# A change to a kernel

A Trainium2 kernel in raw Bass. Each change is traced through the code before it is run; then its result is given, and at the end why.

## The inputs

The reference program's inputs, by name, type and shape:

~~~text
x: float32 [128, 32, 512]
cond_128: float32 [128, 128]
L0_cond_W0: float32 [128, 128]
L0_cond_b0: float32 [128]
L0_cond_W1: float32 [128, 128]
L0_cond_b1: float32 [128]
L0_cond_W2: float32 [128, 8]
L0_cond_b2: float32 [8]
L0_cond_weight: float32 [8, 32, 32, 1]
L0_cond_bias_k: float32 [8, 32]
L0_ffn_W_base: float32 [512, 512]
L0_ffn_b_base: float32 [512]
L0_ffn_W_router: float32 [8, 512]
L0_ffn_b_router: float32 [8]
L0_ffn_lora_A: float32 [8, 512, 16]
L0_ffn_lora_B: float32 [8, 16, 512]
~~~

## The kernel

This version passes the check below.

~~~python
from contextlib import ExitStack
import concourse.bass as bass
from concourse import mybir
F32 = mybir.dt.float32
F32R = mybir.dt.float32r
U16 = mybir.dt.uint16
ALU = mybir.AluOpType
ACT = mybir.ActivationFunctionType
AX_X = mybir.AxisListType.X
LEAST = -3.4028235e38
P = 128
CH = 32
SPT = P // CH
E = 8
def adaln_ffn_program(nc: bass.Bass, x, cond, wk, proj, b_row, lora_b, consts, out):
    TOK, D = x.shape
    TILES = TOK // P
    C = D // P
    B = TOK // CH
    TERMS, GROUPS = 4, 3
    ROWS = CH * GROUPS
    K = CH // TERMS
    assert wk.shape[0] == ROWS
    HALF = (proj.shape[1] // C - P) // 2
    ER = lora_b.shape[0]
    R = ER // E
    BH, HH, EH = D // 2, ER // 2, E // 2
    assert HALF == BH + HH + EH and ER == P
    OG = P // CH
    NG = CH // OG
    EARLY = 8
    AHEAD = 6
    LAST = TILES - 1
    FIRST_TRANSPOSE_AT, TRANSPOSE_AT, LORA_AT, LATE_LORA_AT = 16, 12, 20, 18
    LATE = range(TILES - 4)
    BY_DMA = range(1, TILES - 4)
    SMALL = HALF - BH
    QUARTER = HALF // 2
    SIDE = QUARTER - SMALL
    BUFS = 3
    ctx = ExitStack()
    with ctx:
        def sb(name, shape, dt=F32):
            return ctx.enter_context(nc.sbuf_tensor(name, shape, dt))
        def sem(name):
            return ctx.enter_context(nc.semaphore(name))
        xs = sb("xs", [P, TILES + 1, D])
        mixm = sb("mixm", [P, TILES, P])
        agg_late = sb("agg_late", [P, NG, B - SPT * EARLY])
        y_hi = sb("y_hi", [P, 2, C, P], F32R)
        y_lo = sb("y_lo", [P, 2, C, P], F32R)
        proj_raw = sb("proj_raw", [P, C, 2 * HALF + P])
        proj_sum = sb("proj_sum", [P, 2, HALF])
        proj_sum_b = sb("proj_sum_b", [P, 2, HALF])
        v0 = sb("v0", [P, 2, HALF])
        proj_hi = sb("proj_hi", [P, C, 2, HALF], F32R)
        proj_lo = sb("proj_lo", [P, C, 2, HALF], F32R)
        lb_raw = sb("lb_raw", [P, D])
        lb_hi = sb("lb_hi", [P, 2 * D], F32R)
        lb_lo = sb("lb_lo", [P, 2 * D], F32R)
        csum_all = sb("csum", [P, 2 * (HALF + SMALL)])
        ones = sb("ones", [P, P])
        ones8 = sb("ones8", [P, E])
        b_base = sb("b_base", [P, D])
        ab_row = sb("ab_row", [P, 2, D])
        warm = sb("warm", [P, 1])
        cond_sb = sb("cond_sb", [P, cond.shape[1]])
        const_sb = sb("const_sb", [P, consts.shape[1]])
        wk_raw = sb("wk_raw", [ROWS, wk.shape[1]])
        wk_signed = sb("wk_signed", [ROWS, wk.shape[1]], F32R)
        wk_terms = sb("wk_terms", [ROWS, wk.shape[1]], F32R)
        h0 = sb("h0", [P, B])
        h1 = sb("h1", [P, B])
        lg = sb("lg", [B, K])
        nmx = sb("nmx", [B, 1])
        esum = sb("esum", [B, 1])
        rsum = sb("rsum", [B, 1])
        att = sb("att", [B, 2 * GROUPS, 2, K], F32R)
        attT = sb("attT", [ROWS, B], F32R)
        abias = sb("abias", [P, TILES, 1])
        zb = sb("zb", [P, TILES, E])
        tau = sb("tau", [P, 2])
        hb = sb("hb", [P, 2, ER])
        g = sb("g", [P, 2, ER])
        g_parts = sb("g_parts", [P, 2, 2, ER], U16)
        gT_parts = sb("gT_parts", [P, 2, 2, P], U16)
        gT = sb("gT", [P, 2, P])
        gT_hi = sb("gT_hi", [P, 2, P], F32R)
        gT_lo = sb("gT_lo", [P, 2, P], F32R)
        at = 0
        def columns(n, tile):
            nonlocal at
            at += n
            return tile[:, at - n:at]
        embT, w0, b0, w1, w2, b2, b_router, b1, sign, is_lo = (columns(n, cond_sb) for n in (B, P, 1, P, K, K, E, 1, 1, 1))
        FIRST = B + P + 1
        at = 0
        ident, inv_k = (columns(n, const_sb) for n in (P, E))
        ps_y_all = ctx.enter_context(nc.psum_tensor("ps_y", [P, 2, 512], F32))
        ps_o_all = ctx.enter_context(nc.psum_tensor("ps_o", [P, 2 * BUFS, 512], F32))
        ps_o_flat = ps_o_all[:, :, :].rearrange("p b n -> p (b n)")
        def ps_y(p):
            return ps_y_all[:, p, :].rearrange("p (c n) -> p c n", c=C)
        def ps_out(t):
            b = 2 * (t % BUFS)
            return ps_o_all[:, b:b + 2, :]
        def ps_half(t, h):
            return ps_out(t)[:, h, SMALL * (1 - h):SMALL * (1 - h) + HALF]
        def ps_base(t):
            return ps_out(t)[:, :, SMALL:HALF]
        def ps_small(t):
            b = 2 * (t % BUFS) * 512 + HALF
            return ps_o_flat[:, b:b + 2 * (512 - HALF)].rearrange("p (h n) -> p h n", h=2)[:, :, 0:SMALL]
        def ps_gT(t):
            return ps_out(t)[:, 1, HALF:HALF + P]
        csum_base = csum_all[:, :].rearrange("p (h n) -> p h n", h=2)[:, :, 0:BH]
        csum_small = csum_all[:, BH:BH + 2 * SMALL].rearrange("p (h n) -> p h n", h=2)
        def raw(c):
            return proj_raw[:, c, 0:2 * HALF].rearrange("p (h n) -> p h n", h=2)
        def route_scratch(bank, first):
            return [bank[:, first + n * E:first + (n + 1) * E] for n in range(5)]
        ps_mid_last, ps_outer_last = ps_out(LAST)[:, 0, 0:HALF], ps_out(LAST)[:, 1, 0:HALF]
        ps_small_last = ps_mid_last[:, SIDE:SIDE + 2 * SMALL].rearrange("p (h n) -> p h n", h=2)
        ps_mid_base = ps_out(LAST)[:, 0, 0:2 * (HALF - SIDE)].rearrange("p (h n) -> p h n", h=2)[:, :, 0:SIDE]
        ps_outer_base = ps_outer_last.rearrange("p (h n) -> p h n", h=2)
        ps_gT_last = ps_y_all[:, LAST % 2, 256:256 + P]
        ps_scratch_last = ps_out(LAST)[:, 0, :]
        def mid(row):
            return row[:, QUARTER:QUARTER + 2 * SIDE].rearrange("p (h n) -> p h n", h=2)
        def outer(row):
            return row[:, 0:2 * (D - QUARTER)].rearrange("p (h n) -> p h n", h=2)[:, :, 0:QUARTER]
        ps_h0, ps_h1, ps_lg = ps_y_all[:, 0, 0:B], ps_y_all[:, 1, 0:B], ps_y_all[:, 0, 128:128 + K]
        ps_ex = ps_y_all[:, 0, 136:136 + K]
        ps_attT, ps_abias = ps_y_all[0:ROWS, 1, 128:128 + B], ps_y_all[:, 0, 256:256 + B]
        ps_warm = ps_o_all[:, 3, 0:2 * P]
        ps_csum = ps_o_all[:, 2:4, 0:HALF]
        ps_csum_base = ps_o_flat[:, 2 * 512:2 * 512 + 2 * (512 + SMALL)].rearrange("p (h n) -> p h n", h=2)[:, :, 0:BH]
        ps_csum_small = ps_o_flat[:, 2 * 512 + BH:3 * 512 + BH].rearrange("p (h n) -> p h n", h=2)[:, :, 0:SMALL]
        ps_agg = ps_o_all[:, 4:6, :].rearrange("p c (g b) -> p (c g) b", b=B)
        cond_in, mlp_in, wk_in = sem("cond_in"), sem("mlp_in"), sem("wk_in")
        b_row_in, const_in, lb_in = sem("b_row_in"), sem("const_in"), sem("lb_in")
        proj_in = [sem(f"proj_in{c}") for c in range(C)]
        x_in = [sem(f"x_in{t}") for t in range(TILES)]
        warm_set, warmed, stored, ones_set, ones8_set = (sem(n) for n in ("warm_set", "warmed", "stored", "ones_set", "ones8_set"))
        h0_mm, h0_done, h1_mm, h1_done, lg_mm = (sem(n) for n in ("h0_mm", "h0_done", "h1_mm", "h1_done", "lg_mm"))
        soft, exp_done, att_done = sem("soft"), sem("exp_done"), sem("att_done")
        att_mm, attT_done, abias_mm, abias_done = (sem(n) for n in ("att_mm", "attT_done", "abias_mm", "abias_done"))
        agg_mm, mixm_zeroed, mixm_act, mixm_dve = (sem(n) for n in ("agg_mm", "mixm_zeroed", "mixm_act", "mixm_dve"))
        agg_act, agg_dve = sem("agg_act"), sem("agg_dve")
        proj_hi_done = [sem(f"proj_hi_done{c}") for c in range(C)]
        csum_mm, wk_split = sem("csum_mm"), sem("wk_split")
        csum_small_done, csum_base_done = sem("csum_small_done"), sem("csum_base_done")
        proj_added, proj_added_b, proj_sum_done = sem("proj_added"), sem("proj_added_b"), sem("proj_sum_done")
        v0_mm, v0_done = sem("v0_mm"), sem("v0_done")
        proj_lo_done = [sem(f"proj_lo_done{c}") for c in range(C)]
        lb_hi_done, lb_lo_done = sem("lb_hi_done"), sem("lb_lo_done")
        zb_part, zb_done = sem("zb_part"), sem("zb_done")
        x_ab_done, x_sum_done, ab_row_done = sem("x_ab_done"), sem("x_sum_done"), sem("ab_row_done")
        y_mm, y_hi_done, y_lo_done = sem("y_mm"), sem("y_hi_done"), sem("y_lo_done")
        proj_mm, g_done, gT_mm, gT_hi_done, gT_lo_done = (sem(n) for n in ("proj_mm", "g_done", "gT_mm", "gT_hi_done", "gT_lo_done"))
        parted, gT_in, joined = sem("parted"), sem("gT_in"), sem("joined")
        z_done, zs_done, cs_done, tau_done, wgt_done = (sem(n) for n in ("z_done", "zs_done", "cs_done", "tau_done", "wgt_done"))
        out_mm, out_done = sem("out_mm"), sem("out_done")
        half_mm, half_done = sem("half_mm"), sem("half_done")
        mid_mm, mid_done, outer_mm, outer_done = (sem(n) for n in ("mid_mm", "mid_done", "outer_mm", "outer_done"))
        def late_mix(copy, j, s):
            q = slice(CH * s, CH * s + CH)
            return copy(mixm[q, EARLY:TILES, q].rearrange("p t (g j) -> p j t g", j=OG)[:, j],
                        agg_late[CH * j:CH * j + CH].rearrange("p g (t s) -> p s t g", s=SPT)[:, s])
        x_t = x.rearrange("(t p) d -> t p d", p=P)
        out_t = out.rearrange("(t p) d -> t p d", p=P)
        block = ctx.enter_context(nc.Block())
        @block.sync
        def _(sp):
            def load(t):
                sp.dma_start(xs[:, t, :], x_t[t]).then_inc(x_in[t], 16)
            def store(t):
                sp.wait_ge(out_done, t + 1)
                sp.dma_start(out_t[t], xs[:, t, :]).then_inc(stored, 16)
            w = proj.shape[1] // C
            def load_proj(c):
                sp.dma_start(proj_raw[:, c, :], proj[:, c * w:(c + 1) * w]).then_inc(proj_in[c], 16)
            sp.dma_start(cond_sb[:, 0:FIRST], cond[:, 0:FIRST]).then_inc(cond_in, 16)
            load_proj(0)
            sp.dma_start(wk_raw[:, :], wk).then_inc(wk_in, 16)
            load_proj(1)
            sp.dma_start(const_sb[:, :], consts).then_inc(const_in, 16)
            load_proj(2)
            load_proj(3)
            load(1)
            load(2)
            sp.dma_start(lb_raw[:, :], lora_b).then_inc(lb_in, 16)
            load(0)
            sp.dma_start(b_base[:, :], b_row.broadcast_to([P, D])).then_inc(b_row_in, 16)
            for t in range(3, AHEAD):
                load(t)
            for t in range(LAST - 1):
                if t + AHEAD < TILES:
                    load(t + AHEAD)
                store(t)
            xs_last = xs[:, LAST:TILES + 1, :].rearrange("p t d -> p (t d)")
            sp.wait_ge(mid_done, 1)
            sp.dma_start(mid(out_t[LAST]), mid(xs_last)).then_inc(stored, 16)
            row = out_t[LAST].rearrange("p (h n) -> p h n", h=2)
            sp.wait_ge(outer_done, 1)
            sp.dma_start(row[:, 0, 0:QUARTER], outer(xs_last)[:, 0]).then_inc(stored, 16)
            sp.wait_ge(half_done, 1)
            sp.dma_start(out_t[LAST - 1][:, 0:BH], xs[:, LAST - 1, 0:BH]).then_inc(stored, 16)
            sp.wait_ge(stored, 16 * (TILES + 3))
        @block.gpsimd
        def _(pool):
            nc.gpsimd.memset(warm[:, :], 0.0).then_inc(warm_set, 1)
            nc.gpsimd.memset(ones[:, :], 1.0).then_inc(ones_set, 1)
            nc.gpsimd.memset(ones8[:, :], 1.0).then_inc(ones8_set, 1)
            nc.gpsimd.memset(mixm[:, 0:EARLY, :], 0.0).then_inc(mixm_zeroed, 1)
            nc.gpsimd.memset(mixm[:, EARLY:TILES, :], 0.0).then_inc(mixm_zeroed, 1)
            def residual(t):
                if t == 0:
                    pool.wait_ge(x_in[0], 16)
                else:
                    pool.wait_ge(y_mm, t)
                pool.wait_ge(ab_row_done, t + 1)
                nc.gpsimd.tensor_tensor(xs[:, t, :], xs[:, t, :], ab_row[:, t % 2, :], ALU.add).then_inc(x_ab_done, 1)
                pool.wait_ge(b_row_in, 16)
                pool.wait_ge(x_ab_done, t + 1)
                nc.gpsimd.tensor_tensor(xs[:, t, :], xs[:, t, :], b_base[:, :], ALU.add).then_inc(x_sum_done, 1)
            def lo_proj(c):
                pool.wait_ge(proj_hi_done[c], 1)
                nc.gpsimd.tensor_tensor(proj_lo[:, c, :, :], raw(c), proj_hi[:, c, :, :].bitcast(F32),
                                        ALU.subtract).then_inc(proj_lo_done[c], 1)
            pool.wait_ge(wk_split, 2)
            pool.wait_ge(proj_in[0], 16)
            pool.wait_ge(proj_in[1], 16)
            nc.gpsimd.tensor_tensor(proj_sum[:, :, :], raw(0), raw(1), ALU.add).then_inc(proj_added, 1)
            pool.wait_ge(proj_added, 1)
            pool.wait_ge(proj_added_b, 1)
            for h in range(2):
                nc.gpsimd.tensor_tensor(proj_sum[:, h, :], proj_sum[:, h, :], proj_sum_b[:, h, :],
                                        ALU.add).then_inc(proj_sum_done, 1)
            def router_bias(tiles, done):
                n = len(range(TILES)[tiles])
                for h in range(2):
                    zh = zb[:, tiles, EH * h:EH * h + EH]
                    nc.gpsimd.tensor_tensor(zh, abias[:, tiles, :].broadcast_to([P, n, EH]),
                                            csum_small[:, h, HH:SMALL].unsqueeze(1).broadcast_to([P, n, EH]),
                                            ALU.mult).then_inc(zb_part, 1)
                pool.wait_ge(zb_part, 2 * done)
                nc.gpsimd.tensor_tensor(zb[:, tiles, :], zb[:, tiles, :], b_router.unsqueeze(1).broadcast_to([P, n, E]),
                                        ALU.add).then_inc(zb_done, 1)
            lo_proj(1)
            lo_proj(2)
            pool.wait_ge(abias_done, SPT)
            pool.wait_ge(csum_small_done, 1)
            pool.wait_ge(mlp_in, 16)
            router_bias(slice(0, EARLY), 1)
            lo_proj(3)
            residual(0)
            residual(1)
            router_bias(slice(EARLY, TILES), 2)
            for t in range(2, TILES):
                residual(t)
        @block.scalar
        def _(act):
            def hi_y(t):
                act.wait_ge(y_mm, t)
                nc.scalar.copy(y_hi[:, t % 2, :, :], ps_y(t % 2)).then_inc(y_hi_done, 1)
            def hi_proj(c):
                act.wait_ge(proj_in[c], 16)
                nc.scalar.copy(proj_hi[:, c, :, :], raw(c)).then_inc(proj_hi_done[c], 1)
            def scale_csum(t):
                if t >= 2:
                    act.wait_ge(x_ab_done, t - 1)
                nc.scalar.activation(ab_row[:, t % 2, :].rearrange("p (h n) -> p h n", h=2), csum_base,
                                     ACT.Copy, scale=abias[:, t, :]).then_inc(ab_row_done, 1)
            def hi_gT(t, ps, count):
                act.wait_ge(gT_mm, count if t < BY_DMA[0] else count - len(BY_DMA))
                nc.scalar.copy(gT_hi[:, t % 2, :], ps).then_inc(gT_hi_done, 1)
            def part_g(t):
                p, n = t % 2, t - BY_DMA[0] + 1
                act.wait_ge(g_done, t + 1)
                nc.scalar.copy(g_parts[:, p, :, :], g[:, p, :].bitcast(U16).rearrange("p (n h) -> p h n", h=2)).then_inc(parted, 1)
                act.wait_ge(parted, n)
                act.dma_start_transpose(gT_parts[:, p, :, :], g_parts[:, p, :, :].rearrange("p h n -> p (h n)")).then_inc(gT_in, 16)
            def join_g(t):
                p, n = t % 2, t - BY_DMA[0] + 1
                act.wait_ge(gT_in, 16 * n)
                nc.scalar.copy(gT[:, p, :].bitcast(U16).rearrange("p (n h) -> p h n", h=2), gT_parts[:, p, :, :]).then_inc(joined, 1)
                act.wait_ge(joined, n)
                nc.scalar.copy(gT_hi[:, p, :], gT[:, p, :]).then_inc(gT_hi_done, 1)
            def lay_out_mix(tiles, pairs):
                for j, s in pairs:
                    q = slice(CH * s, CH * s + CH)
                    cp = nc.scalar.copy(mixm[q, tiles, q].rearrange("p t (g j) -> p j t g", j=OG)[:, j],
                                        ps_agg[CH * j:CH * j + CH].rearrange("p g (t s) -> p s t g", s=SPT)[:, s, tiles])
                return cp
            act.dma_start(cond_sb[:, FIRST:], cond[:, FIRST:]).then_inc(mlp_in, 16)
            act.wait_ge(warm_set, 1)
            nc.scalar.activation(warm[:, :], warm[:, :], ACT.Gelu).then_inc(warmed, 1)
            act.wait_ge(cond_in, 16)
            act.wait_ge(h0_mm, 1)
            nc.scalar.activation(h0[:, :], ps_h0, ACT.Gelu, bias=b0).then_inc(h0_done, 1)
            act.wait_ge(mlp_in, 16)
            act.wait_ge(h1_mm, 1)
            nc.scalar.activation(h1[:, :], ps_h1, ACT.Gelu, bias=b1).then_inc(h1_done, 1)
            act.wait_ge(warmed, 1)
            nc.scalar.activation(warm[:, :], warm[:, :], ACT.Exp).then_inc(warmed, 1)
            act.wait_ge(soft, 2)
            nc.scalar.activation(ps_ex, lg[:, :], ACT.Exp, bias=nmx[:, :],
                                 accum_out=esum[:, :]).then_inc(exp_done, 1)
            for c in range(1, C - 1):
                hi_proj(c)
            quadrants = [(j, s) for j in range(OG // 2) for s in range(SPT)]
            act.wait_ge(agg_mm, 1)
            act.wait_ge(mixm_zeroed, 1)
            lay_out_mix(slice(0, EARLY), quadrants).then_inc(mixm_act, 1)
            for h in range(2):
                act.wait_ge(v0_mm, h + 1)
                nc.scalar.copy(v0[:, h, :], ps_out(0)[:, h, 0:HALF]).then_inc(v0_done, 1)
            hi_proj(C - 1)
            hi_y(1)
            act.wait_ge(csum_small_done, 1)
            nc.scalar.copy(csum_base, ps_csum_base).then_inc(csum_base_done, 1)
            act.wait_ge(abias_done, SPT)
            act.wait_ge(csum_base_done, 1)
            scale_csum(0)
            act.wait_ge(lb_in, 16)
            nc.scalar.copy(lb_hi[:, 0:D], lb_raw[:, :]).then_inc(lb_hi_done, 1)
            hi_y(2)
            late = slice(0, P // 2)
            nc.scalar.copy(agg_late[late], ps_agg[late, :, SPT * EARLY:]).then_inc(agg_act, 1)
            hi_gT(0, ps_gT(0), 1)
            scale_csum(1)
            act.wait_ge(mixm_zeroed, 2)
            act.wait_ge(agg_act, 1)
            for t in range(1, LAST - 1):
                hi_y(t + 2)
                if t - 1 in BY_DMA:
                    join_g(t - 1)
                if t in BY_DMA:
                    part_g(t)
                scale_csum(t + 1)
                if t not in BY_DMA:
                    hi_gT(t, ps_gT(t), t + 1)
                if t <= 4:
                    for j, s in quadrants[2 * t - 2:2 * t]:
                        cp = late_mix(nc.scalar.copy, j, s)
                    if t == 4:
                        cp.then_inc(mixm_act, 1)
            scale_csum(LAST)
            hi_gT(LAST, ps_gT_last, LAST)
            hi_gT(LAST - 1, ps_gT(LAST - 1), TILES)
            row = out_t[LAST].rearrange("p (h n) -> p h n", h=2)
            xs_last = xs[:, LAST:TILES + 1, :].rearrange("p t d -> p (t d)")
            act.wait_ge(outer_done, 1)
            act.dma_start(row[:, 1, BH - QUARTER:BH], outer(xs_last)[:, 1]).then_inc(stored, 16)
            act.wait_ge(half_done, 2)
            act.dma_start(out_t[LAST - 1][:, BH:D], xs[:, LAST - 1, BH:D]).then_inc(stored, 16)
        @block.vector
        def _(dve):
            def lo_proj(c):
                dve.wait_ge(proj_hi_done[c], 1)
                nc.vector.tensor_tensor(proj_lo[:, c, :, :], raw(c), proj_hi[:, c, :, :].bitcast(F32),
                                        ALU.subtract).then_inc(proj_lo_done[c], 1)
            dve.wait_ge(proj_in[0], 16)
            nc.vector.tensor_copy(proj_hi[:, 0, :, :], raw(0)).then_inc(proj_hi_done[0], 1)
            lo_proj(0)
            dve.wait_ge(lg_mm, 1)
            dve.wait_ge(mlp_in, 16)
            nc.vector.tensor_tensor(lg[:, :], ps_lg, b2, ALU.add).then_inc(soft, 1)
            dve.wait_ge(soft, 1)
            nc.vector.tensor_reduce(nmx[:, :], lg[:, :], AX_X, ALU.max, negate=True).then_inc(soft, 1)
            dve.wait_ge(wk_in, 16)
            nc.vector.tensor_scalar(wk_signed[:, :], wk_raw[:, :], sign[0:ROWS], None, ALU.mult).then_inc(wk_split, 1)
            dve.wait_ge(wk_split, 1)
            nc.vector.scalar_tensor_tensor(wk_terms[:, :], wk_raw[:, :], is_lo[0:ROWS], wk_signed[:, :].bitcast(F32),
                                           ALU.mult, ALU.add).then_inc(wk_split, 1)
            dve.wait_ge(exp_done, 1)
            nc.vector.reciprocal(rsum[:, :], esum[:, :]).then_inc(soft, 1)
            dve.wait_ge(soft, 3)
            att_hi, att_lo = att[:, :, 0, :], att[:, :, 1, :]
            ex = ps_ex.unsqueeze(1).broadcast_to([B, 2 * GROUPS, K])
            nc.vector.tensor_scalar(att_hi, ex, rsum[:, :], None, ALU.mult).then_inc(soft, 1)
            dve.wait_ge(soft, 4)
            nc.vector.scalar_tensor_tensor(att_lo, ex, rsum[:, :], att_hi.bitcast(F32),
                                           ALU.mult, ALU.subtract).then_inc(att_done, 1)
            dve.wait_ge(att_mm, 1)
            nc.vector.tensor_copy(attT[:, :], ps_attT).then_inc(attT_done, 1)
            dve.wait_ge(proj_in[2], 16)
            dve.wait_ge(proj_in[3], 16)
            nc.vector.tensor_tensor(proj_sum_b[:, :, :], raw(2), raw(3), ALU.add).then_inc(proj_added_b, 1)
            quadrants = [(j, s) for j in range(OG // 2, OG) for s in range(SPT)]
            def lay_out_mix(tiles, pairs):
                for j, s in pairs:
                    q = slice(CH * s, CH * s + CH)
                    cp = nc.vector.tensor_copy(mixm[q, tiles, q].rearrange("p t (g j) -> p j t g", j=OG)[:, j],
                                               ps_agg[CH * j:CH * j + CH].rearrange("p g (t s) -> p s t g", s=SPT)[:, s, tiles])
                return cp
            dve.wait_ge(agg_mm, 1)
            dve.wait_ge(mixm_zeroed, 1)
            lay_out_mix(slice(0, EARLY), quadrants).then_inc(mixm_dve, 1)
            dve.wait_ge(abias_mm, 1)
            for s in range(SPT):
                q = slice(CH * s, CH * s + CH)
                nc.vector.tensor_copy(abias[q, :, 0], ps_abias[q].rearrange("p (t s) -> p s t", s=SPT)[:, s]).then_inc(abias_done, 1)
            dve.wait_ge(csum_mm, 1)
            nc.vector.tensor_copy(csum_small, ps_csum_small).then_inc(csum_small_done, 1)
            def lo_y(t):
                dve.wait_ge(y_hi_done, t)
                nc.vector.tensor_tensor(y_lo[:, t % 2, :, :], ps_y(t % 2), y_hi[:, t % 2, :, :].bitcast(F32),
                                        ALU.subtract).then_inc(y_lo_done, 1)
            lo_y(1)
            dve.wait_ge(ones8_set, 1)
            dve.wait_ge(const_in, 16)
            def lo_gT(t, ps, count):
                dve.wait_ge(gT_hi_done, count)
                nc.vector.tensor_tensor(gT_lo[:, t % 2, :], ps, gT_hi[:, t % 2, :].bitcast(F32),
                                        ALU.subtract).then_inc(gT_lo_done, 1)
            def route(t, ps, scratch, count):
                p = t % 2
                z, zs, cs, tau_k, wgt = scratch
                dve.wait_ge(proj_mm, count)
                nc.vector.tensor_tensor(z.rearrange("p (h e) -> p h e", h=2), ps[:, :, HH:HH + EH],
                                        zb[:, t, :].rearrange("p (h e) -> p h e", h=2), ALU.add).then_inc(z_done, 1)
                nc.vector.scalar_tensor_tensor(hb[:, p, :].rearrange("p (h n) -> p h n", h=2), csum_small[:, :, 0:HH],
                                               abias[:, t, :], ps[:, :, 0:HH],
                                               ALU.mult, ALU.add)
                dve.wait_ge(z_done, count)
                nc.vector.max(zs, z).then_inc(zs_done, 1)
                dve.wait_ge(zs_done, count)
                nc.vector.tensor_tensor_scan(cs, ones8[:, :], zs, -1.0, ALU.mult, ALU.add).then_inc(cs_done, 1)
                dve.wait_ge(cs_done, count)
                nc.vector.tensor_tensor_reduce(tau_k, cs, inv_k, 1.0, LEAST, ALU.mult, ALU.max,
                                               tau[:, p:p + 1]).then_inc(tau_done, 1)
                dve.wait_ge(tau_done, count)
                nc.vector.tensor_scalar(wgt, z, tau[:, p:p + 1], 0.0,
                                        ALU.subtract, ALU.max).then_inc(wgt_done, 1)
                dve.wait_ge(wgt_done, count)
                nc.vector.tensor_tensor(g[:, p, :].rearrange("p (e r) -> p e r", e=E),
                                        hb[:, p, :].rearrange("p (e r) -> p e r", e=E),
                                        wgt.unsqueeze(2).broadcast_to([P, E, R]), ALU.mult).then_inc(g_done, 1)
            def finish(t):
                dve.wait_ge(x_sum_done, t + 1)
                dve.wait_ge(out_mm, t + 1)
                nc.vector.tensor_tensor(xs[:, t, :].rearrange("p (h n) -> p h n", h=2), ps_base(t),
                                        xs[:, t, :].rearrange("p (h n) -> p h n", h=2), ALU.add).then_inc(out_done, 1)
            for t in range(LAST - 1):
                if t in (0, EARLY):
                    dve.wait_ge(zb_done, 1 if t == 0 else 2)
                route(t, ps_small(t), route_scratch(ps_out(t)[:, 0, :], HALF + SMALL), t + 1)
                lo_y(t + 2)
                if t - 1 in BY_DMA:
                    lo_gT(t - 1, gT[:, (t - 1) % 2, :], t)
                if t == 0:
                    late = slice(P // 2, P)
                    nc.vector.tensor_copy(agg_late[late], ps_agg[late, :, SPT * EARLY:]).then_inc(agg_dve, 1)
                    lo_gT(0, ps_gT(0), 1)
                    dve.wait_ge(lb_hi_done, 1)
                    nc.vector.tensor_tensor(lb_lo[:, 0:D], lb_raw[:, :], lb_hi[:, 0:D].bitcast(F32),
                                            ALU.subtract).then_inc(lb_lo_done, 1)
                    dve.wait_ge(mixm_zeroed, 2)
                    dve.wait_ge(agg_dve, 1)
                elif t not in BY_DMA:
                    lo_gT(t, ps_gT(t), t + 1)
                elif t <= 4:
                    for j, s in quadrants[2 * t - 2:2 * t]:
                        cp = late_mix(nc.vector.tensor_copy, j, s)
                    if t == 4:
                        cp.then_inc(mixm_dve, 1)
                if t - 1 in LATE:
                    finish(t - 1)
                if t not in LATE and t < LAST - 2:
                    finish(t)
            route(LAST, ps_small_last, route_scratch(ps_scratch_last, HALF), LAST)
            route(LAST - 1, ps_small(LAST - 1), route_scratch(ps_out(LAST - 1)[:, 0, :], HALF + SMALL), TILES)
            lo_gT(LAST, ps_gT_last, LAST)
            finish(LAST - 2)
            lo_gT(LAST - 1, ps_gT(LAST - 1), TILES)
            xs_last = xs[:, LAST:TILES + 1, :].rearrange("p t d -> p (t d)")
            dve.wait_ge(x_sum_done, TILES)
            dve.wait_ge(mid_mm, 1)
            nc.vector.tensor_tensor(mid(xs_last), ps_mid_base, mid(xs_last), ALU.add).then_inc(mid_done, 1)
            dve.wait_ge(outer_mm, 1)
            nc.vector.tensor_tensor(outer(xs_last), ps_outer_base, outer(xs_last), ALU.add).then_inc(outer_done, 1)
            for h in range(2):
                dve.wait_ge(half_mm, h + 1)
                xh = xs[:, LAST - 1, h * BH:(h + 1) * BH]
                nc.vector.tensor_tensor(xh, ps_base(LAST - 1)[:, h], xh, ALU.add).then_inc(half_done, 1)
        @block.tensor
        def _(pe):
            one = nc.const_aps.tensor(1.0, [P, 1], mybir.dt.bfloat16)
            def keep_busy(n):
                for _ in range(n):
                    nc.tensor.matmul(ps_warm, one.broadcast_to([P, P]), one.broadcast_to([P, 2 * P]), start=True, stop=True)
            def first_tile(c, h):
                if h == 0:
                    pe.wait_ge(proj_in[c], 16)
                mm = nc.tensor.matmul(ps_out(0)[:, h, 0:HALF], proj_raw[:, c, 2 * HALF:], proj_raw[:, c, h * HALF:(h + 1) * HALF],
                                      start=(c == 0), stop=(c == C - 1), skip_group_check=True)
                if c == C - 1:
                    mm.then_inc(v0_mm, 1)
            keep_busy(12)
            pe.wait_ge(cond_in, 16)
            nc.tensor.matmul(ps_h0, w0, embT, start=True, stop=True).then_inc(h0_mm, 1)
            keep_busy(3)
            pe.wait_ge(mlp_in, 16)
            pe.wait_ge(h0_done, 1)
            nc.tensor.matmul(ps_h1, w1, h0[:, :], start=True, stop=True).then_inc(h1_mm, 1)
            first_tile(0, 0)
            pe.wait_ge(h1_done, 1)
            nc.tensor.matmul(ps_lg, h1[:, :], w2, start=True, stop=True).then_inc(lg_mm, 1)
            first_tile(0, 1)
            first_tile(1, 0)
            first_tile(1, 1)
            pe.wait_ge(att_done, 1)
            pe.wait_ge(const_in, 16)
            nc.tensor.transpose(ps_attT, att[:, :, :, :].bitcast(F32).rearrange("p g n k -> p (g n k)"), ident).then_inc(att_mm, 1)
            first_tile(2, 0)
            def aggregate(n, ps):
                q, at = slice(n // 4 * CH, n // 4 * CH + CH), n % 4 * P
                return nc.tensor.matmul(ps, wk_terms[q, at:at + P], attT[q, :], start=True, stop=True)
            pe.wait_ge(attT_done, 1)
            pe.wait_ge(wk_split, 2)
            aggregate(NG, ps_abias).then_inc(abias_mm, 1)
            for n in range(NG):
                mm = aggregate(n, ps_agg[:, n, :])
            mm.then_inc(agg_mm, 1)
            first_tile(2, 1)
            for h in range(2):
                first_tile(3, h)
            pe.wait_ge(ones_set, 1)
            for h in range(2):
                pe.wait_ge(proj_sum_done, h + 1)
                mm = nc.tensor.matmul(ps_csum[:, h, :], ones[:, :], proj_sum[:, h, :], start=True, stop=True)
            mm.then_inc(csum_mm, 1)
            def mix_chunk(t, c, ps):
                return nc.tensor.matmul(ps[:, c, :], xs[:, t, c * P:(c + 1) * P], mixm[:, t, :], start=True, stop=True)
            def mix(t):
                pe.wait_ge(x_in[t], 16)
                for c in range(C):
                    mm = mix_chunk(t, c, ps_y(t % 2))
                mm.then_inc(y_mm, 1)
            def project(t, first, last):
                for m in range(first, last):
                    c, n, h = m // 6, m % 6 // 2, m % 2
                    a, b = ((y_hi, proj_hi), (y_hi, proj_lo), (y_lo, proj_hi))[n]
                    if t == 1 and m % 6 == 0:
                        pe.wait_ge(proj_hi_done[c], 1)
                        pe.wait_ge(proj_lo_done[c], 1)
                    mm = nc.tensor.matmul(ps_half(t, h), a[:, t % 2, c, :], b[:, c, h, :],
                                          start=(m < 2), stop=(m >= 6 * C - 2), skip_group_check=True)
                return mm
            def transpose_g(t, ps, count, start=False):
                pe.wait_ge(g_done, count)
                nc.tensor.matmul(ps, g[:, t % 2, :], ident, is_transpose=True, start=start, stop=True,
                                 skip_group_check=True).then_inc(gT_mm, 1)
            def lora_half(t, h):
                for n, (a, b) in enumerate(((gT_hi, lb_hi), (gT_hi, lb_lo), (gT_lo, lb_hi))):
                    mm = nc.tensor.matmul(ps_base(t)[:, h], a[:, t % 2, :], b[:, h * BH:(h + 1) * BH],
                                          start=False, stop=(n == 2), skip_group_check=True)
                return mm
            def lora_out(t):
                pe.wait_ge(gT_lo_done, t + 1)
                lora_half(t, 0)
                lora_half(t, 1).then_inc(out_mm, 1)
            pe.wait_ge(mixm_act, 1)
            pe.wait_ge(mixm_dve, 1)
            mix(1)
            pe.wait_ge(v0_done, 2)
            for h in range(2):
                mm = nc.tensor.matmul(ps_half(0, h), mixm[:, 0, :], v0[:, h, :], start=True, stop=True,
                                      skip_group_check=True)
            mm.then_inc(proj_mm, 1)
            pe.wait_ge(abias_done, SPT)
            mix(2)
            for t in range(1, LAST - 1):
                pe.wait_ge(y_lo_done, t)
                if t == 1:
                    pe.wait_ge(csum_small_done, 1)
                    pe.wait_ge(csum_base_done, 1)
                if t == 2:
                    pe.wait_ge(agg_act, 1)
                    pe.wait_ge(agg_dve, 1)
                if t >= BUFS:
                    pe.wait_ge(out_done, t - BUFS + 1)
                at = FIRST_TRANSPOSE_AT if t == 1 else TRANSPOSE_AT
                project(t, 0, at)
                if t - 1 not in BY_DMA:
                    transpose_g(t - 1, ps_gT(t - 1), t)
                project(t, at, LATE_LORA_AT)
                if t == 2:
                    pe.wait_ge(lb_lo_done, 1)
                if t - 2 in LATE:
                    lora_out(t - 2)
                project(t, LATE_LORA_AT, LORA_AT)
                if t - 1 not in LATE:
                    lora_out(t - 1)
                project(t, LORA_AT, 6 * C).then_inc(proj_mm, 1)
                if t + 2 == EARLY:
                    pe.wait_ge(mixm_act, 2)
                    pe.wait_ge(mixm_dve, 2)
                mix(t + 2)
            pe.wait_ge(y_lo_done, LAST - 1)
            pe.wait_ge(out_done, LAST - BUFS)
            project(LAST - 1, 0, 3 * C)
            transpose_g(LAST - 2, ps_gT(LAST - 2), LAST - 1)
            def project_last(cols, ps, first, last):
                for m in range(first, last):
                    c, (a, b) = m // 3, ((y_hi, proj_hi), (y_hi, proj_lo), (y_lo, proj_hi))[m % 3]
                    quarters = b[:, c, :, :].rearrange("p h n -> p (h n)").rearrange("p (q n) -> p q n", q=4)
                    mm = nc.tensor.matmul(ps, a[:, LAST % 2, c, :], quarters[:, cols, :], start=(m == 0),
                                          stop=(m == 3 * C - 1), skip_group_check=True)
                return mm
            def lora_last(ps, cols):
                for n, (a, b) in enumerate(((gT_hi, lb_hi), (gT_hi, lb_lo), (gT_lo, lb_hi))):
                    mm = nc.tensor.matmul(ps, a[:, LAST % 2, :], cols(b), start=False, stop=(n == 2), skip_group_check=True)
                return mm
            MID, OUTER = slice(1, 3), slice(0, 4, 3)
            pe.wait_ge(y_lo_done, LAST)
            pe.wait_ge(out_done, LAST - BUFS + 1)
            project_last(MID, ps_mid_last, 0, 3 * C).then_inc(proj_mm, 1)
            project(LAST - 1, 3 * C, 6 * C).then_inc(proj_mm, 1)
            lora_out(LAST - 2)
            transpose_g(LAST, ps_gT_last, LAST, start=True)
            project_last(OUTER, ps_outer_last, 0, 7)
            transpose_g(LAST - 1, ps_gT(LAST - 1), TILES)
            project_last(OUTER, ps_outer_last, 7, 10)
            pe.wait_ge(gT_lo_done, LAST)
            lora_last(ps_mid_base, mid).then_inc(mid_mm, 1)
            project_last(OUTER, ps_outer_last, 10, 3 * C)
            lora_last(ps_outer_base, outer).then_inc(outer_mm, 1)
            pe.wait_ge(gT_lo_done, TILES)
            for h in range(2):
                lora_half(LAST - 1, h).then_inc(half_mm, 1)
def kernel(x, cond_128, L0_cond_W0, L0_cond_b0, L0_cond_W1, L0_cond_b1, L0_cond_W2, L0_cond_b2, L0_cond_weight,
           L0_cond_bias_k, L0_ffn_W_base, L0_ffn_b_base, L0_ffn_W_router, L0_ffn_b_router, L0_ffn_lora_A,
           L0_ffn_lora_B):
    import numpy as np
    import concourse.bacc as bacc
    from concourse.bass_utils import run_bass_kernel_spmd
    x = np.asarray(x)
    S, ch, D = x.shape
    _, _, R = L0_ffn_lora_A.shape
    K = L0_cond_W2.shape[1]
    wbT = np.asarray(L0_ffn_W_base).T.reshape(D, 2, D // 2)
    la = np.asarray(L0_ffn_lora_A).transpose(1, 0, 2).reshape(D, 2, E * R // 2)
    wrT = np.asarray(L0_ffn_W_router).T.reshape(D, 2, E // 2)
    x0T = x.reshape(S * ch, D)[:128].T
    halves = [np.concatenate([wbT[:, 0], la[:, 0], wrT[:, 0]], axis=1), np.concatenate([la[:, 1], wrT[:, 1], wbT[:, 1]], axis=1)]
    proj = np.concatenate(halves, axis=1)
    proj = np.concatenate([proj, x0T], axis=1).reshape(D // 128, 128, -1).transpose(1, 0, 2).reshape(128, -1)
    def rows(v):
        return np.repeat(np.asarray(v)[None], 128, axis=0)
    is_lo = (np.arange(128) // (2 * K) % 2).astype(np.float32)[:, None]
    sign = 1 - 2 * is_lo
    cond = np.concatenate([np.asarray(cond_128).T, np.asarray(L0_cond_W0), np.asarray(L0_cond_b0)[:, None],
                           np.asarray(L0_cond_W1), np.asarray(L0_cond_W2), rows(L0_cond_b2), rows(L0_ffn_b_router),
                           np.asarray(L0_cond_b1)[:, None], sign, is_lo], axis=1)
    wk = np.concatenate([np.asarray(L0_cond_weight).reshape(K, -1)] + [np.asarray(L0_cond_bias_k)] * (128 // ch), axis=1)
    wk = np.concatenate([wk, np.zeros((K, 3 * 128), wk.dtype)], axis=1)
    wk = np.repeat(wk.reshape(K, 3, -1).transpose(1, 0, 2)[:, None], 32 // K, axis=1).reshape(96, -1)
    b_row = np.asarray(L0_ffn_b_base)[None]
    lora_b = np.asarray(L0_ffn_lora_B).reshape(E * R, D)
    consts = np.zeros((128, 128 + E), np.float32)
    consts[:, :128] = np.eye(128, dtype=np.float32)
    consts[:, 128:] = np.float32(1.0) / np.arange(1, E + 1, dtype=np.float32)
    arrays = {"x_in_dram": x.reshape(S * ch, D), "cond_dram": cond, "wk_dram": wk, "proj_dram": proj,
              "b_row_dram": b_row, "lora_b_dram": lora_b, "consts_dram": consts}
    arrays = {n: np.ascontiguousarray(a) for n, a in arrays.items()}
    nc = bacc.Bacc("TRN2", target_bir_lowering=False, num_devices=1)
    args = [nc.dram_tensor(n, a.shape, mybir.dt.from_np(a.dtype), kind="ExternalInput").ap() for n, a in arrays.items()]
    args.append(nc.dram_tensor("out_dram", (S * ch, D), F32, kind="ExternalOutput").ap())
    adaln_ffn_program(nc, *args)
    r = run_bass_kernel_spmd(nc, [arrays], core_ids=[0])
    return r.results[0]["out_dram"].reshape(S, ch, D)
~~~

## The check

Each version is built for the chip and then run in the instruction-level simulator with its race detector on. The run must end, and the outputs must be finite and agree with the reference within bounds. A version can fail by a data race, a semaphore race, a deadlock, NaN or inf, wrong values, a read of memory that it has not written, or a refusal by the build. The simulator fills memory that was never written with NaN and refuses most reads of bytes that still belong to an earlier tile.

## Change 1, to the kernel above

~~~diff
--- before.py
+++ after.py
@@ -515,14 +515,16 @@
             pe.wait_ge(const_in, 16)
             nc.tensor.transpose(ps_attT, att[:, :, :, :].bitcast(F32).rearrange("p g n k -> p (g n k)"), ident).then_inc(att_mm, 1)
             first_tile(2, 0)
-            def aggregate(n, ps):
-                q, at = slice(n // 4 * CH, n // 4 * CH + CH), n % 4 * P
+            def aggregate(place, ps):
+                q, at = slice(place // 3 * CH, place // 3 * CH + CH), place % 3 * P
                 return nc.tensor.matmul(ps, wk_terms[q, at:at + P], attT[q, :], start=True, stop=True)
             pe.wait_ge(attT_done, 1)
             pe.wait_ge(wk_split, 2)
-            aggregate(NG, ps_abias).then_inc(abias_mm, 1)
-            for n in range(NG):
-                mm = aggregate(n, ps_agg[:, n, :])
+            aggregate(7, ps_agg[:, 3, :])
+            aggregate(8, ps_agg[:, 7, :])
+            aggregate(6, ps_abias).then_inc(abias_mm, 1)
+            for place, n in enumerate((0, 1, 2, 4, 5, 6)):
+                mm = aggregate(place, ps_agg[:, n, :])
             mm.then_inc(agg_mm, 1)
             first_tile(2, 1)
             for h in range(2):
@@ -656,7 +658,7 @@
                            np.asarray(L0_cond_W1), np.asarray(L0_cond_W2), rows(L0_cond_b2), rows(L0_ffn_b_router),
                            np.asarray(L0_cond_b1)[:, None], sign, is_lo], axis=1)
     wk = np.concatenate([np.asarray(L0_cond_weight).reshape(K, -1)] + [np.asarray(L0_cond_bias_k)] * (128 // ch), axis=1)
-    wk = np.concatenate([wk, np.zeros((K, 3 * 128), wk.dtype)], axis=1)
+    wk = wk.reshape(K, 9, 128)[:, [0, 1, 2, 4, 5, 6, 8, 3, 7]]
     wk = np.repeat(wk.reshape(K, 3, -1).transpose(1, 0, 2)[:, None], 32 // K, axis=1).reshape(96, -1)
     b_row = np.asarray(L0_ffn_b_base)[None]
     lora_b = np.asarray(L0_ffn_lora_B).reshape(E * R, D)
~~~

### Trace

1. The diff, in order.
- `aggregate(place, ps)` replaces `aggregate(n, ps)`. The row slice becomes `place // 3 * CH` and the column offset `place % 3 * P`, which changes the reads of `wk_terms` and `attT`.
- The issue order changes. Two new calls write `ps_agg[:, 3, :]` (place 7) and `ps_agg[:, 7, :]` (place 8), then `ps_abias` comes from place 6 with `abias_mm`. A loop over `(0, 1, 2, 4, 5, 6)` follows with places 0 to 5, and the last matmul carries `agg_mm`.
- On the host, the zero padding of `wk` to 12 blocks goes. A reshape to 9 blocks of 128 and a permutation `[0, 1, 2, 4, 5, 6, 8, 3, 7]` replace it.

2. Does the host reshape fit? `K = CH // TERMS` is 8. `NG = CH // OG` is 32 / 4 = 8 weight blocks, 8 * 128 = 1024 columns. The bias is repeated `128 // ch` = 4 times, 32 columns each, for 128 more. That makes 1152 = 9 * 128, so `wk.reshape(K, 9, 128)` is exact, and indexing with a list keeps the shape (8, 9, 128). The next line's `wk.reshape(K, 3, -1)` gives (8, 3, 384), the transpose and `[:, None]` give (3, 1, 8, 384), the repeat by 32 // 8 = 4 gives (3, 4, 8, 384), and the final shape is (96, 384). `assert wk.shape[0] == ROWS` holds with 32 * 3 = 96.

3. Does each place hold the block its output wants? The permutation puts blocks 0, 1, 2 at places 0, 1, 2 (rows 0:32), blocks 4, 5, 6 at places 3, 4, 5 (rows 32:64), and blocks 8, 3, 7 at places 6, 7, 8 (rows 64:96).
- First call: place 7 reads rows 64:96, columns 128:256, which is block 3, into `ps_agg[:, 3, :]`.
- Second call: place 8 reads columns 256:384, which is block 7, into `ps_agg[:, 7, :]`.
- Third call: place 6 reads columns 0:128, block 8, the bias, into `ps_abias`.
- Loop: (0,0), (1,1), (2,2), (3,4), (4,5), (5,6), each matching the permutation. All eight groups and the bias are written once.

4. Is every operand filled before it is read? `wk_raw`, `wk_signed` and `wk_terms` take their width from `wk.shape[1]`, now 384, and the two vector ops cover `[:, :]`. The largest end column is 256 + 128 = 384, in bounds. `sign` and `is_lo` depend on the partition within 0:96 only, and the 32-row term pattern is the same in all three groups. `attT` holds three copies of the attention terms in its 96 rows, since `att` has `2 * GROUPS` copies from a broadcast. Thus a block may sit on any row group. `attT_done` and `wk_split` at 2 are still waited for, before the first new call.

5. Operand legality. Both operands start at partition 0, 32 or 64, with K = 32. The Trainium skill allows row tile starts at 0/32/64/96, and the two operands of each call share the start. Row start 64 was already used for the bias, with the same dtypes.

6. Semaphores. `abias_mm` gets one increment as before. `agg_mm` gets one, on place 5 (block 6), and its readers on Scalar and Vector read all of `ps_agg`, blocks 3 and 7 included. Does the one increment cover places 7 and 8 on another row tile? The Trainium skill's TensorE page says that matmuls start and end in program order and that a single increment on the last tile is sound. Places 7 and 8 precede place 5 in the stream, so the wait covers them.

7. Is any PSUM content still wanted in the written banks? `ps_agg` occupies banks 4 and 5 of `ps_o_all`; `ps_warm` is bank 3, and `first_tile` writes banks 0 and 1. No earlier reader of 4 or 5 exists. `ps_abias` is in the first `ps_y` bank with `ps_ex`, whose reads end before `att_done`, which TensorE awaited before the transpose. `start=True` clears the whole bank's bits, but each group is a single overwriting matmul, so the data of a neighbouring group stays.

8. Row tiles and banks. The view `p c (g b) -> p (c g) b` with 8 groups over two banks fits B = 128, that is four groups per bank: 0 to 3 in bank 4, 4 to 7 in bank 5. `B = TOK // CH` is 4096 / 32 = 128. Before, rows 0:32 wrote bank 4, rows 32:64 wrote bank 5 and rows 64:96 wrote the `ps_y` bank: one row tile per bank. Now row tile 64 writes bank 4 (place 7) and bank 5 (place 8), while row tile 0 writes bank 4 and row tile 32 writes bank 5. The Trainium skill's PSUM page says that two TensorE writes from different row tiles into one bank and quadrant at one time collide, and that software must keep them apart. No semaphore stands between place 7 and place 0.

9. Can they overlap? Places 7, 8 and 6 use the same row tile, so they stream one behind another. Taking the first to write in an interval of length N, place 7 writes during [0, N], place 8 during [N, 2N], place 6 during [2N, 3N]. Place 0 is on row tile 0 and may run beside place 6, but it starts no earlier, since starts are in program order. Its bank 4 writes begin near 2N, one whole matmul after place 7 ended. While place 6 runs, its target is the `ps_y` bank, so no bank is shared. Place 3 (bank 5) comes after places 0, 1 and 2 and is further still from place 8. Places 2 (bank 4) and 3 (bank 5) may overlap, in different banks, as blocks 3 and 4 could before.

10. What remains open is whether the check treats different row tiles as unordered. Only that strict reading would call place 7 against place 0 a bank conflict. The two also write disjoint columns, and both are on TensorE's in-order stream.

11. Weighing. The permutation, shapes, counts and readiness all close. The riskiest new access is place 7 and place 0 in bank 4 from different row tiles. It is kept apart by the two same-row-tile matmuls in between, `aggregate(8, ps_agg[:, 7, :])` and `aggregate(6, ps_abias)`. The version is expected to pass, with a bank conflict as the main alternative.

Verdict before the run: it passes the check (chance of passing: 66 in 100).

### Result

The version failed with a data race.

~~~text
PsumBankConflict: PSUM bank conflict (core 0): PE WRITE(ps_o) and the earlier PE WRITE(ps_o) both use PSUM bank 6, partitions 0-31, and nothing orders them: the earlier instruction is PE instruction #25 and engine PE is only synchronized with PE instructions through #23. PSUM collision: two Tensor Engine matmuls from different row tiles (stationary operands at SBUF partitions 64 and 0, tiling mode 32x128) write the same PSUM bank quadrant (partitions 0-127 and 0-127) without ordering. The PE array runs different row tiles of one tiling mode concurrently; on trn2 this is NRT error 1004 (PSUM_COLLISION) at 4 or more fp32 columns per matmul and silently wrong sums at 1-2 columns.
Prior Instruction I-1528 :  PE Matmult wait:S[wk_split]>=2 out=[dt.float32@ps_o_set+2432:[[3072, 128], [1, 128]]] in=[dt.float32r@attT_set+8192:[[128, 32], [1, 128]], dt.float32r@wk_terms_set+24704:[[384, 32], [1, 128]]] start_tensor_calc=True stop_tensor_calc=True tile_size=(32, 128) tile_position=(64, 0) 
Current Instruction I-1531 :  PE Matmult out=[dt.float32@ps_o_set+2048:[[3072, 128], [1, 128]]] in=[dt.float32r@attT_set:[[128, 32], [1, 128]], dt.float32r@wk_terms_set:[[384, 32], [1, 128]]] start_tensor_calc=True stop_tensor_calc=True tile_size=(32, 128) tile_position=(0, 0) 
~~~

## Trying a fix

Step 8 found it: the earlier I-1528 at partition 64 (#25) is place 7, current I-1531 at partition 0 is place 0, and reported bank 6 is bank 4 of `ps_o`. Step 9's spacing is no ordering. One wait on `abias_mm` also separates place 8 from place 3.

~~~diff
--- before.py
+++ after.py
@@ -524,4 +524,5 @@
             aggregate(8, ps_agg[:, 7, :])
             aggregate(6, ps_abias).then_inc(abias_mm, 1)
+            pe.wait_ge(abias_mm, 1)
             for place, n in enumerate((0, 1, 2, 4, 5, 6)):
                 mm = aggregate(place, ps_agg[:, n, :])
~~~

The increment rides on place 6, which follows places 7 and 8, and matmuls complete in order, so the wait orders all three before places 0 and 3. The count of `abias_mm` stays 1 and its producer precedes the wait, so no deadlock arises. Places 0 to 2 share one row tile and bank, places 3 to 5 another. The remaining risk is a second fault in the new layout, which the recount makes unlikely. Chance of passing: 94 in 100.

The patched version passed the check.

The pass bears out that the missing order between row tiles was the only fault the check found; the patched version was not run on a chip. The added `pe.wait_ge(abias_mm, 1)` is a real completion wait and cures the fault. Since it waits for place 6 as well as place 8, it gives up the overlap of place 6 with place 0, which no shared bank forbids. All of the change stays, and the code shows no other place to mend.

## Why change 1 failed

The PSUM page of the Trainium skill decides the case: different row tiles may not access one bank at the same time, and software must synchronize them. Before the change, rows 0:32 wrote groups 0 to 3, rows 32:64 groups 4 to 7 and rows 64:96 `ps_abias`, so these writes had one row tile per bank.

An overlap on the chip would be a collision. Whether places 7 and 0, with places 8 and 6 between them, overlap there is not run and not settled.

The trace in hindsight. Step 9 went wrong. Step 8 had found the exact pair, and its line "No semaphore stands between place 7 and place 0" is the fault. Step 9 then replaced the missing wait with a time estimate, "Its bank 4 writes begin near 2N", and treated two intervening matmuls as an order. Step 10 left open whether row tiles count as unordered, though the PSUM rule used in step 8 already gives that ordering to software. Its remark on disjoint columns does not help either: the rule goes by bank and quadrant, and the two reported outputs are themselves disjoint columns of one bank. Step 11 then called those two matmuls what keeps the pair apart.

Step 6's use of in-order completion is sound for `agg_mm`, whose readers wait on it, but in the failing version place 0 waits on nothing from place 7: after `pe.wait_ge(wk_split, 2)` there is no PE wait before the loop. The patched version uses the same in-order completion soundly, because TensorE itself now waits on the increment of place 6. The 128-column outputs in the message confirm the layout that step 8 inferred.

To carry over. When a change moves matmul operands to another row tile, list the row tiles that write each PSUM bank and quadrant, and require a wait or an explicit drain between writes to it from different row tiles of one tiling mode; intervening matmuls and issue order do not replace it.
